# Windowed attention, MLP, global attention and slot-routed experts for a vision transformer

A Trainium2 kernel in raw Bass, and a series of changes to it. Each change is traced through the code, then its result is given.

Eight 16 by 16 images are handled as four pairs; the tensor, vector and scalar engines run body_a once per pair for windowed attention and body_b once per pair for the MLP, and later phases do full attention and the slot experts. Normalised tokens are turned by the tensor engine into PSUM bank 7, copied to xt by the scalar engine and split by the vector engine into high and low parts in xs, which product multiplies with the split weights. In body_a, 18 score units pass through PSUM banks 0 to 3 for the scores, 4 and 5 for the turned exponentials and 6 and 7 for the outputs. The vector engine takes the maxima and the reciprocals of the sums, the scalar engine the exponentials, and Pool gathers the windows and borders. Counting semaphores order all of it; some start at 1 so that the first trip's waits on the previous trip pass.

## The inputs

The reference program's inputs, by name, type and shape:

~~~text
x: float32 [8, 16, 16, 192]
L0_conv_n1_w: float32 [192]
L0_conv_n1_b: float32 [192]
L0_conv_qkv_w: float32 [192, 576]
L0_conv_qkv_b: float32 [576]
L0_conv_proj_w: float32 [192, 192]
L0_conv_proj_b: float32 [192]
L0_conv_rel_pos_h: float32 [27, 16]
L0_conv_rel_pos_w: float32 [27, 16]
L0_conv_n2_w: float32 [192]
L0_conv_n2_b: float32 [192]
L0_conv_lin1_w: float32 [192, 768]
L0_conv_lin1_b: float32 [768]
L0_conv_lin2_w: float32 [768, 192]
L0_conv_lin2_b: float32 [192]
L1_attn_W_qkv: float32 [192, 576]
L1_attn_b_qkv: float32 [576]
L1_attn_W_out: float32 [192, 192]
L1_attn_b_out: float32 [192]
L1_ffn_phi: float32 [4, 256, 192]
L1_ffn_w1: float32 [4, 192, 768]
L1_ffn_b1: float32 [4, 768]
L1_ffn_w2: float32 [4, 768, 192]
L1_ffn_b2: float32 [4, 192]
~~~

## The kernel

This version passes the check below. Parts that the changes do not touch are left out, as marked.

~~~python
from contextlib import ExitStack
import concourse.bass as bass
from concourse import mybir
P = 128
F32 = mybir.dt.float32
F32R = mybir.dt.float32r
BF16 = mybir.dt.bfloat16
ALU = mybir.AluOpType
ACT = mybir.ActivationFunctionType
AX = mybir.AxisListType
B, H, W, D = 8, 16, 16, 192
T = H * W
TT = T // P
PAIRS = B // 2
NT = 2 * TT
N = NT * P
R1 = D - P
MLP = 4 * D
MC = MLP // P
WS, NH, HD = 14, 12, 16
G, HG = 3, 4
HP = NH // 2
HALF = WS // 2
QT = HALF * WS
QR = HALF * W
EW = W - WS
EREAL = 2 * H * EW
EPAD = WS * WS - EW * EW
EKEYS = EREAL + EPAD
UH = 2
MAIN = 2 * NH // UH
UNITS = MAIN + NH // UH
OUTS = UNITS // 2
V_BANKS = 7, 6, 5
REL_BANKS = (2, 4, 5, 1), (7, 3, 6, 0)
AH, AD = 3, 64
NE, NS = 4, 256
ST = NE * NS // P
CQ, CK, CV = 0, G * P, 2 * G * P
CL1 = CV + D
CA = CL1 + MLP
CAV = CA + 3 * P
CPHI = CA + 3 * D
CW1 = CPHI + NE * NS
WALL = CW1 + NE * MLP
CHUNK = 256
N1, CQB, CKB, N2, L1B = (2 * G + n for n in (0, 4, 6, 8, 12))
E1B = L1B + MC
NCHUNK = WALL // CHUNK
QKV_CHUNKS = -(-CL1 // CHUNK)
QKV = QKV_CHUNKS * CHUNK
A_CHUNKS = CW1 // CHUNK
L2ROW = 96
VB = 7 * HD
EPS = 1e-5
NEG = -1.0e30
def build(nc, x, xe, wall0, wall1, rel, wp, w2a, w2e, bias_cols, bias_rows, b2r, c_ident, c_keys,
          c_border, c_mask, out):
    with ExitStack() as ctx:
        def sb(name, shape, dt=F32):
            return ctx.enter_context(nc.sbuf_tensor(name, shape, dt))
        def sem(name):
            return ctx.enter_context(nc.semaphore(name))
        xres = sb("xres", [P, B * TT, D])
        ws = sb("ws", [P, 4, CW1], F32R)
        with nc.sbuf_tensor("room", [P, 4 * (WALL - CW1)], F32) as room:
            pass
        wx = sb("wx", [P, 4, WALL - CW1], F32R)
        xs = sb("xs", [P, 3, N + P + 4 * QT], F32R)
        ident = sb("ident", [P, P])
        wproj = sb("wproj", [P, 2, 2, D])
        bcol = sb("bcol", [P, 48])
        brow = sb("brow", [P, 2, D])
        stage = sb("stage", [P, 2, CHUNK])
        st6 = sb("st6", [P, NT + 1, 6])
# ... lines 76 to 78 left out
        xn = sb("xn", [P, NT + 1, 256])
        xt = sb("xt", [P, 2, N + P])
        nm = sb("nm", [P, 2, HG])
        rs = sb("rs", [P, 2, HG])
        cnm = nm.rearrange("p a b -> p (a b)").rearrange("p (a b) -> p a b", b=2)
        AREA = 16640
        area = sb("area", [P, AREA])
        ps = ctx.enter_context(nc.psum_tensor("ps", [P, 8, 512], F32))
        def views(spec):
            got, at = [], 0
            for shape in spec:
                size = 1
                for n in shape:
                    size *= n
                v = area[:, at:at + size]
                if len(shape) == 2:
                    v = v.rearrange("p (a b) -> p a b", b=shape[1])
                elif len(shape) == 3:
                    v = v.rearrange("p (a b c) -> p a b c", b=shape[1], c=shape[2])
                elif len(shape) == 4:
                    v = v.rearrange("p (a b c d) -> p a b c d", b=shape[1], c=shape[2], d=shape[3])
                got.append(v)
                at += size
            assert at <= AREA, at
            return got
# ... lines 104 to 117 left out
        CAT = MC * N + MC * D
        (_, cqk, cq2, cv, _, cp, cpt, co) = views([
            (CAT,), (2, 2, N), (2, 2, N), (2 * NT, AH, AD + 1), (376,), (2, 3 * P), (2, 3 * P), (NT, D)])
        CU = 2 * AH
        CUNITS = PAIRS * CU
# ... lines 123 to 138 left out
        w_split, q_hi, q_lo = (
            sem(n) for n in ("w_split", "q_hi", "q_lo"))
        ln_mv, ln_rstd, ln_xn, ln_tr, ln_tr_e, ln_xt, ln_xt_e, ln_hi, ln_split = (
            sem(n) for n in ("ln_mv", "ln_rstd", "ln_xn", "ln_tr", "ln_tr_e", "ln_xt", "ln_xt_e", "ln_hi", "ln_split"))
        a_q, a_k, a_v, a_qraw, a_ka, a_kb, a_ve, a_kae, a_rel, a_qa = (
            sem(n) for n in ("a_q", "a_k", "a_v", "a_qraw", "a_ka", "a_kb", "a_ve", "a_kae", "a_rel", "a_qa"))
        a_qw, a_qb, a_xw, a_hi = (
            sem(n) for n in ("a_qw", "a_qb", "a_xw", "a_hi"))
        a_s, a_nm, a_p, a_t, a_pta, a_o, a_own, a_on = (
            sem(n) for n in ("a_s", "a_nm", "a_p", "a_t", "a_pta", "a_o", "a_own", "a_on"))
        o_tr, o_td, o_ta, o_proj, o_res = (
            sem(n) for n in ("o_tr", "o_td", "o_ta", "o_proj", "o_res"))
        b_h, b_gelu, b_y, b_res = (
            sem(n) for n in ("b_h", "b_gelu", "b_y", "b_res"))
# ... lines 153 to 162 left out
        mm = nc.tensor.matmul
        def product(out_, wcols, xcols, weights_moving=False):
            x0, x1, x2 = xcols
            c0, c1 = wcols
            w_ = ws[:, :, c0:c1] if c0 < CW1 else wx[:, :, c0 - CW1:c1 - CW1]
            pairs = [(w_[:, 0], x0), (w_[:, 1], x0), (w_[:, 0], x1), (w_[:, 2], x2), (w_[:, 3], x2)]
            for n, (wp_, xp_) in enumerate(pairs):
                l, r = (xp_, wp_) if weights_moving else (wp_, xp_)
                last = mm(out_, l, r, start=n == 0, stop=n == len(pairs) - 1)
            return last
        def xcols(a, b):
            return [xs[:, k, a:b] for k in range(3)]
        def scols(a, b):
            return [s[:, a:b] for s in slots]
        def loop(eng, body):
            with eng.Fori(0, PAIRS - 1) as it:
                body(it, True)
            body(PAIRS - 1, False)
        def unit(u):
            if u < MAIN:
                return QR, 2, 2 * QT, u // HP, u % HP
            return P, 1, EKEYS, None, u - MAIN
        def operands(a):
            return a % 2 * G + a // 2
        from_one = dict(pe=(a_v, a_s, b_y, d_st, d_o, d_y, o_proj), dve=(o_res, b_res, a_on, d_res, d_ye, d_ss),
                        act=(b_gelu, d_gelu, a_pta))
        def start_counts(eng, name):
            for s_ in from_one[name]:
                eng.sem_inc(s_, 1)
        def slot_cols(t, b, h):
            return t.rearrange("p (e b s) -> p e b s", e=NE, b=2)[:, 2 * h:2 * h + 2, b, :]
        gate = [sem(f"gate_{n}") for n in ("pe", "dve", "pool")]
        def gated(eng, n):
            eng.sem_inc(gate[n], 1)
        def position_terms(copy, cols, q):
            got = ps[:, REL_BANKS[cols][q], 0:384]
            got = got.rearrange("p (a y k) -> p a y k", k=4, a=2 * G) if cols else \
                got.rearrange("p (k a x) -> p a k x", k=4, a=2 * G)
            for r in range(HG):
                rows = slice(64 * (r % 2) + 32 * cols, 64 * (r % 2) + 32 * cols + 32)
                to = qs[rows, r // 2 * 2 * G:(r // 2 + 1) * 2 * G].rearrange("p a (y x) -> p a y x", x=W)
                to = to[:, :, :, 4 * q:4 * q + 4] if cols else to[:, :, 4 * q:4 * q + 4, :]
                last = copy(to, got[32 * r:32 * r + 32])
            return last
        block = ctx.enter_context(nc.Block())
        @block.sync
        def _(sp):
            sp.dma_start(xres[:, 0:NT, :], x[0:N].rearrange("(t p) d -> p t d", p=P)).then_inc(ld_x, 16)
            sp.dma_start(xedge, xe[0]).then_inc(ld_x, 16)
            for k, wall in enumerate((wall0, wall1)):
                sp.dma_start(first[:, k], wall[:, 0:QKV]).then_inc(ld_q, 16)
            for dst, src in ((ident[:], c_ident), (bcol[:], bias_cols), (brow[:], bias_rows), (kc, c_keys),
                             (kec, c_border), (pt[:, 0, 0, 0:P], c_mask)):
                sp.dma_start(dst, src).then_inc(ld_c, 16)
            sp.wait_ge(setup_pool, 3)
            for r in range(HG):
                q = slice(32 * r, 32 * r + 32)
                sp.dma_start(relt[q, :, q], rel[q]).then_inc(ld_p, 16)
            sp.dma_start(xres[:, NT:, :], x[N:].rearrange("(t p) d -> p t d", p=P)).then_inc(ld_r, 16)
            sp.dma_start(wproj[:], wp).then_inc(ld_r, 16)
# ... lines 223 to 236 left out
        def _(pool):
# ... lines 238 to 251 left out
            def split_chunk(c, k, experts=False, final=False):
# ... lines 253 to 255 left out
                if experts:
                    to, cols = wx, bass.ds(c * CHUNK - CW1, CHUNK)
                nc.gpsimd.tensor_copy(to[:, 0, cols], stage[:, 0, :]).then_inc(pool_own, 1)
                nc.gpsimd.tensor_copy(to[:, 2, cols], stage[:, 1, :]).then_inc(pool_own, 1)
                pool.wait_ge(pool_own, k + 2)
                nc.gpsimd.tensor_tensor(to[:, 1, cols], stage[:, 0, :], to[:, 0, cols].bitcast(F32), ALU.subtract)\
# ... lines 262 to 278 left out
            def body(it, nxt, chunks):
                n = 4 * per + 1
                base = it * n + k0
                pool.wait_ge(ln_split, it + 1)
                pool.wait_ge(a_v, 1 + it * 3)
                gated(pool, 2)
                for k in range(3):
                    nc.gpsimd.tensor_copy(xs[:, k, N + P:].rearrange("p (i y x) -> p i y x", i=2, x=WS),
                                          xs[:, k, 0:N].bitcast(F32).rearrange("p (i y x) -> p i y x", i=2, x=W)[:, :, 0:WS, 0:WS])\
                        .then_inc(a_xw, 1)
                pool.wait_ge(a_ka, it + 1)
                pool.wait_ge(a_kb, it * 2 + 2)
                pool.wait_ge(a_s, 1 + it * UNITS)
                gated(pool, 2)
                kf = ka.rearrange("p g i t -> p (g i) t")
                kef = kae.rearrange("p g i t -> p (g i) t")
                nc.gpsimd.tensor_copy(kef[:, :, 0:WS * EW].rearrange("p a (y x) -> p a y x", x=EW),
                                      kf[:, :, 0:WS * W].rearrange("p a (y x) -> p a y x", x=W)[:, :, :, WS:W])\
                                          .then_inc(a_kae, 1)
                nc.gpsimd.tensor_copy(kef[:, :, EREAL // 2:EREAL], kf[:, :, WS * W:T]).then_inc(a_kae, 1)
                pool.wait_ge(a_qa, it * 4 + 4)
                pool.wait_ge(a_qw, it * 4 + 4)
                gated(pool, 2)
                nc.gpsimd.tensor_copy(qb[:, :, 0:EREAL // 2].rearrange("p a (y x) -> p a y x", x=EW),
                                      qs.rearrange("p a (y x) -> p a y x", x=W)[:, :, :, WS:W]).then_inc(a_qb, 1)
                nc.gpsimd.tensor_copy(qb[:, :, EREAL // 2:EREAL], qs[:, :, WS * W:T]).then_inc(a_qb, 1)
                if nxt:
                    norm_scale(it + 1, NT + 1, base + 1)
# ... lines 307 to 337 left out
        def _(dve):
            V = nc.vector
            start_counts(dve, "dve")
            def tiles_of(n, tiles):
                return [xres[:, n * NT + j, :] for j in range(NT)] + ([xedge] if tiles > NT else [])
            def front_norm(f, n, tiles, used=()):
                front_stats(f, n, tiles)
                front_scale(f, n, tiles, range(tiles), used)
# ... lines 346 to 357 left out
            def front_scale(f, n, tiles, js, used=()):
                xt_ = tiles_of(n, tiles)
                if js[0] == 0:
                    dve.wait_ge(ln_rstd, f + 1)
                    dve.wait_ge(ln_tr, 2 * f)
                    for s_, v_ in used:
                        dve.wait_ge(s_, v_)
                for j in js:
                    V.tensor_scalar(xn[:, j, 0:D], xt_[j], mv[:, j, 0:1], rstd[:, j:j + 1], ALU.subtract, ALU.mult)
                    last = V.tensor_scalar(xn[:, j, D:256], xt_[j][:, P:D], mv[:, j, 0:1], rstd[:, j:j + 1],
                                           ALU.subtract, ALU.mult)
                if js[-1] == tiles - 1:
                    last.then_inc(ln_xn, 1)
            def front_split(f, tiles, *used, parts=(0, 1, 2)):
                c = tiles * P
                if 0 in parts:
                    dve.wait_ge(ln_xt, 2 * f + 2)
                    if tiles > NT:
                        dve.wait_ge(ln_xt_e, f + 1)
                    for s_, v_ in used:
                        dve.wait_ge(s_, v_)
                    V.tensor_copy(xs[:, 0, 0:c], xt[:, 0, 0:c])
                    V.tensor_copy(xs[:, 2, 0:c], xt[:, 1, 0:c]).then_inc(ln_hi, 1)
                if 1 in parts:
                    dve.wait_ge(ln_hi, f + 1)
                    V.tensor_tensor(xs[:, 1, 0:c], xt[:, 0, 0:c], xs[:, 0, 0:c].bitcast(F32), ALU.subtract)
                if 2 in parts:
                    V.tensor_tensor(xs[R1:P, 2, 0:c], xt[R1:P, 1, 0:c], xs[R1:P, 2, 0:c].bitcast(F32), ALU.subtract)\
                        .then_inc(ln_split, 1)
            def residual(it, banks, ready, n0, done):
                for b in range(2):
                    dve.wait_ge(ready, 2 * n0 + b + 2)
                    rows = xres[:, bass.ds(it * NT + 2 * b, 2), :]
                    V.tensor_tensor(rows, ps[:, banks[b], 0:2 * D].rearrange("p (t d) -> p t d", d=D), rows,
                                    ALU.add).then_inc(done, 1)
            def heads(v_):
                return v_.rearrange("p a (b c) -> p a b c", c=HD)[:, :, 0:5:4, :]
# ... lines 395 to 398 left out
            V.tensor_scalar(bcol[:, CQB:CQB + 2], bcol[:, CQB:CQB + 2], AD ** -0.5, None, ALU.mult)\
                .then_inc(setup_dve, 1)
            dve.wait_ge(q_hi, 1)
            V.tensor_tensor(ws[:, 1, 0:QKV], first[:, 0], ws[:, 0, 0:QKV].bitcast(F32), ALU.subtract)
            V.tensor_tensor(ws[:, 3, 0:QKV], first[:, 1], ws[:, 2, 0:QKV].bitcast(F32), ALU.subtract)\
                .then_inc(q_lo, 1)
            front_split(0, NT + 1)
            V.memset(room[:, 0:(NT + 3) * HP * VB], 0.0).then_inc(setup_dve, 1)
            dve.wait_ge(setup_dve, 2)
            for v_ in (ve, vee):
                V.memset(v_.rearrange("p t a (b c) -> p (t a) b c", c=HD)[:, :, 2:7:4, :], 1.0)
            for s in range(3):
                rows = slice(EREAL, P) if s < 2 else slice(0, P)
                V.tensor_copy(heads(vee[rows, s]), brow[rows, 0, :].rearrange("p (a b c) -> p a b c", b=2, c=HD))
            V.tensor_copy(maskb[:], pt[:, 0, 0, 0:P])
            V.tensor_copy(identb[:], ident[:]).then_inc(setup_dve, 1)
            def tokens_split(it, nxt, part):
                if part == 0:
                    dve.wait_ge(a_v, 3 * it + 4)
                    dve.wait_ge(ln_xt, 2 * it + 3)
                    V.tensor_copy(xs[:, 0, 0:N], xt[:, 0, 0:N]).then_inc(a_hi, 1)
                if part == 1:
                    dve.wait_ge(a_hi, 2 * it + 1)
                    V.tensor_tensor(xs[:, 1, 0:N], xt[:, 0, 0:N], xs[:, 0, 0:N].bitcast(F32), ALU.subtract)
                if part == 2:
                    dve.wait_ge(ln_xt, 2 * it + 4)
                    V.tensor_copy(xs[:, 2, 0:N], xt[:, 1, 0:N]).then_inc(ln_hi, 1)
                if part == 3:
                    dve.wait_ge(ln_hi, it + 2)
                    last = V.tensor_tensor(xs[R1:P, 2, 0:N], xt[R1:P, 1, 0:N], xs[R1:P, 2, 0:N].bitcast(F32), ALU.subtract)
                    if not nxt:
                        last.then_inc(ln_split, 1)
                if part == 4 and nxt:
                    dve.wait_ge(ln_xt_e, it + 2)
                    V.tensor_copy(xs[:, 0, N:N + P], xt[:, 0, N:])
                    V.tensor_copy(xs[:, 2, N:N + P], xt[:, 1, N:]).then_inc(a_hi, 1)
                    dve.wait_ge(a_hi, 2 * it + 2)
                    V.tensor_tensor(xs[:, 1, N:N + P], xt[:, 0, N:], xs[:, 0, N:N + P].bitcast(F32), ALU.subtract)
                    V.tensor_tensor(xs[R1:P, 2, N:N + P], xt[R1:P, 1, N:], xs[R1:P, 2, N:N + P].bitcast(F32), ALU.subtract)\
                        .then_inc(ln_split, 1)
            def body_a(it, nxt):
                dve.wait_ge(a_k, it * G + 1)
                for r in range(HG):
                    to = ka[64 * (r % 2):64 * (r % 2) + HD, r // 2 * G].rearrange("p i t -> p (i t)")
                    last = V.tensor_scalar(to, ps[32 * r:32 * r + HD, G, :], HD ** -0.5,
                                           bcol[32 * r:32 * r + HD, G:G + 1], ALU.mult, ALU.add)
                last.then_inc(a_ka, 1)
                for q in range(4):
                    dve.wait_ge(a_rel, it * 4 + q + 1)
                    position_terms(V.tensor_copy, 1, q).then_inc(a_qw, 1)
                for i in range(2):
                    dve.wait_ge(a_v, 1 + it * 3 + i + 1)
                    for t in range(2):
                        V.tensor_tensor(heads(ve[0:QT, 2 * i + t]),
                                        ps[0:QT, V_BANKS[i], t * D:t * D + D].rearrange("p (a b c) -> p a b c", b=2, c=HD),
                                        brow[0:QT, 0, :].rearrange("p (a b c) -> p a b c", b=2, c=HD), ALU.add)\
                                            .then_inc(a_ve, 1)
                dve.wait_ge(a_v, 1 + it * 3 + 3)
                for i in range(2):
                    V.tensor_tensor(heads(vee[0:EREAL, i]),
# ... lines 459 to 462 left out
                def sums(d):
                    dve.wait_ge(a_o, it * OUTS + d + 1)
                    n = 2 * QR if 2 * d < MAIN else P
                    V.reciprocal(den[:, d % 2, 0:n], ps[:, 6 + d % 2, 0:n]).then_inc(a_own, 1)
# ... lines 467 to 485 left out
                for u in range(UNITS + 6):
                    if u < UNITS:
                        rows, parts, keys, i, h = unit(u)
                        dve.wait_ge(a_s, 1 + base + u + 1)
                        if u >= 2:
                            dve.wait_ge(a_p, base + u - 1)
                        b0 = UH * (u % 2)
                        V.tensor_reduce(nm[0:rows, u % 2, 0:UH * parts],
                                        ps[0:rows, b0:b0 + UH, 0:parts * keys].rearrange("p h (t k) -> p h t k", k=keys),
                                        AX.X, ALU.max, negate=True).then_inc(a_nm, 1)
                    if u >= 6 and u % 2 == 0:
                        sums((u - 6) // 2)
# ... lines 498 to 502 left out
                            dve.wait_ge(ld_r, 32)
                        front_stats(*front)
                    if u == 2:
                        front_scale(*front, range(0, 3), [(ln_tr_e, it + 1)])
                    if u == 3:
                        front_scale(*front, range(3, front[2]))
                    if u in (7, 9, 11, 13, 15):
                        tokens_split(it, nxt, u // 2 - 3)
                residual(it, (6, 7), o_proj, it, o_res)
            loop(dve, body_a)
            def body_b(it, nxt):
                front_norm(it + (PAIRS + 1), it + 1 if nxt else 0, NT)
                front_split(it + (PAIRS + 1), NT, (b_h, MC * it + MC))
                residual(it, (4, 5), b_y, it, b_res)
            loop(dve, body_b)
            V.memset(cv.rearrange("p a b c -> p (a b c)"), 1.0).then_inc(setup_dve, 1)
            dve.wait_ge(setup_dve, 4)
            def front_low(f, used):
                for s_, v_ in used:
                    dve.wait_ge(s_, v_)
                dve.wait_ge(ln_xt, 2 * f + 1)
                V.tensor_tensor(xs[:, 1, 0:N], ps[:, 7, :], xs[:, 0, 0:N].bitcast(F32), ALU.subtract).then_inc(ln_hi, 1)
                dve.wait_ge(ln_xt, 2 * f + 2)
                V.tensor_tensor(xs[R1:P, 2, 0:N], ps[R1:P, 6, :], xs[R1:P, 2, 0:N].bitcast(F32), ALU.subtract)\
                    .then_inc(ln_split, 1)
            def values_out(j, b, bank):
                dve.wait_ge(c_v, 2 * j + b + 1)
                for t in range(2):
                    last = V.tensor_tensor(cv[:, j % 2 * NT + 2 * b + t, :, 0:AD],
                                           ps[:, bank, t * D:t * D + D].rearrange("p (h c) -> p h c", c=AD),
                                           brow[:, 1, :].rearrange("p (h c) -> p h c", c=AD), ALU.add)
                last.then_inc(c_ve, 1)
            def maxima(w):
                dve.wait_ge(c_s, w + 1)
                if w >= 4:
                    dve.wait_ge(c_p, w - 3)
                V.reduce_max(cnm[:, w % 4, 0:1], ps[:, w % 3, 0:P], AX.X, negate=True)
                V.reduce_max(cnm[:, w % 4, 1:2], ps[:, w % 3, P:3 * P], AX.X, negate=True).then_inc(c_nm, 1)
            def normal(w):
                it, u = divmod(w, CU)
# ... lines 543 to 551 left out
            def image_residual(it, b):
                dve.wait_ge(o_proj, 2 * (PAIRS + it) + b + 2)
                rows = xres[:, it * NT + 2 * b:it * NT + 2 * b + 2, :]
                V.tensor_tensor(rows, ps[:, 7, 0:2 * D].rearrange("p (t d) -> p t d", d=D), rows, ALU.add)\
                    .then_inc(o_res, 1)
            def front_of(j):
                return 2 * PAIRS + j, j % PAIRS, NT
# ... lines 559 to 641 left out
        def _(act):
            A = nc.scalar
            start_counts(act, "act")
            def front_turned(f, tiles, affine):
                for k in range(3 if tiles > NT else 2):
                    front_turned_part(f, affine, k)
            def front_turned_part(f, affine, k):
                def norm(k):
                    if not affine:
                        return {}
                    return dict(scale=bcol[:, affine + k:affine + k + 1], bias=bcol[:, affine + 2 + k:affine + 3 + k])
                if k == 0:
                    act.wait_ge(ln_split, f)
                if k < 2:
                    act.wait_ge(ln_tr, 2 * f + k + 1)
                    A.activation(xt[:, k, 0:N], ps[:, 7, :], ACT.Identity, **norm(k)).then_inc(ln_xt, 1)
                else:
                    act.wait_ge(ln_tr_e, f + 1)
                    for k in range(2):
                        last = A.activation(xt[:, k, N:N + P], ps[:, 7, k * P:k * P + P], ACT.Identity, **norm(k))
                    last.then_inc(ln_xt_e, 1)
            act.wait_ge(ld_q, 32)
            for k in range(2):
                last = A.copy(ws[:, 2 * k, 0:QKV], first[:, k])
            last.then_inc(q_hi, 1)
            act.wait_ge(ld_c, 16 * 6)
            A.copy(ka.rearrange("p a i t -> p (a i) t"), kc.unsqueeze(1).broadcast_to([P, 2 * HP, T]))\
                .then_inc(setup_act, 1)
            front_turned(0, NT + 1, N1)
            A.copy(kae.rearrange("p a i t -> p (a i) t"), kec.unsqueeze(1).broadcast_to([P, 2 * HP, EKEYS]))\
                .then_inc(setup_act, 1)
            act.wait_ge(setup_act, 2)
            act.wait_ge(setup_dve, 1)
            for a in range(HP):
                for r in (0, 1):
                    src = slice(32 * (2 * (a // G) + r), 32 * (2 * (a // G) + r) + HD)
                    last = A.activation(kae[64 * r:64 * r + HD, a, :, EREAL:EKEYS],
                                        kec[src, EREAL:EKEYS].unsqueeze(1).broadcast_to([HD, 2, EPAD]), ACT.Identity,
                                        bias=bcol[src, G + a % G:G + 1 + a % G])
            last.then_inc(setup_act, 1)
            def body_a(it, nxt):
                for g in range(G):
                    act.wait_ge(a_q, it * G + g + 1)
                    A.activation(qraw[:, g, :], ps[:, g, :], ACT.Identity, bias=bcol[:, g:g + 1]).then_inc(a_qraw, 1)
                for g in (1, 2):
                    act.wait_ge(a_k, it * G + g + 1)
                    for r in range(HG):
                        to = ka[64 * (r % 2):64 * (r % 2) + HD, r // 2 * G + g].rearrange("p i t -> p (i t)")
                        last = A.activation(to, ps[32 * r:32 * r + HD, G + g, :], ACT.Identity, scale=HD ** -0.5,
                                            bias=bcol[32 * r:32 * r + HD, G + g:G + g + 1])
                    last.then_inc(a_kb, 1)
                for q in range(4):
                    act.wait_ge(a_rel, it * 4 + q + 1)
                    position_terms(A.copy, 0, q).then_inc(a_qa, 1)
                base = it * UNITS
                for u in range(UNITS + 2):
                    if u >= 2:
                        v = u - 2
                        rows, parts, keys, i, h = unit(v)
                        half, wide = keys // 2, UH * parts * rows
                        act.wait_ge(a_t, base + v + 1)
                        if v >= 4:
                            act.wait_ge(a_o, it * OUTS + v // 2 - 1)
                        A.activation(pts[v % 4][0:half, :, 0:wide], ps[0:half, 4:6, 0:wide], ACT.Copy)\
                            .then_inc(a_pta, 1)
                    if u < UNITS:
                        rows, parts, keys, i, h = unit(u)
                        act.wait_ge(a_nm, base + u + 1)
                        if u >= 3:
                            act.wait_ge(a_t, base + u - 2)
                        for k in range(UH * parts):
                            c0 = k % parts * keys
                            last = A.activation(pp[0:rows, u % 3, k, 0:keys],
                                                ps[0:rows, UH * (u % 2) + k // parts, c0:c0 + keys],
                                                ACT.Exp, bias=nm[0:rows, u % 2, k:k + 1])
                        last.then_inc(a_p, 1)
                    if u in ((5, 9, 13) if nxt else (5, 9)):
                        front_turned_part(it + 1, N1 if nxt else N2, u // 4 - 1)
            loop(act, body_a)
            act.wait_ge(o_res, 1 + 2 * PAIRS)
            def body_b(it, nxt):
                act.wait_ge(b_y, 1 + it * 2)
                for m in range(MC):
                    act.wait_ge(b_h, it * MC + m + 1)
                    A.activation(hT[:, m, :], ps[:, m % 4, :], ACT.Gelu, bias=bcol[:, L1B + m:L1B + m + 1])\
                        .then_inc(b_gelu, 1)
                front_turned(it + (PAIRS + 1), NT, N2 if nxt else 0)
            loop(act, body_b)
            def keys_out(j, k, bank):
# ... lines 731 to 733 left out
                if k == 0:
                    A.activation(cqk[:, j % 2, 0, :], ps[:, bank, :], ACT.Identity, scale=AD ** -0.5,
                                 bias=bcol[:, CQB:CQB + 1]).then_inc(c_qt, 1)
                elif k == 1:
                    A.activation(cqk[:, j % 2, 1, :], ps[:, bank, :], ACT.Identity, bias=bcol[:, CKB:CKB + 1])\
# ... lines 739 to 744 left out
            def exponentials(w):
                act.wait_ge(c_nm, w + 1)
                if w >= 2:
                    act.wait_ge(c_t, w - 1)
                A.activation(cp[:, w % 2, 0:P], ps[:, w % 3, 0:P], ACT.Exp, bias=cnm[:, w % 4, 0:1])
                A.activation(cp[:, w % 2, P:3 * P], ps[:, w % 3, P:3 * P], ACT.Exp, bias=cnm[:, w % 4, 1:2])\
                    .then_inc(c_p, 1)
            def turned_out(w):
                act.wait_ge(c_t, w + 1)
                if w >= 2:
                    act.wait_ge(c_o, w - 1)
                A.activation(cpt[:, w % 2, :], ps[:, 3 + w % 2, 0:3 * P], ACT.Copy).then_inc(c_pt, 1)
            def front_high(f, k, last_v):
                if k == 0:
                    act.wait_ge(c_v, last_v)
                act.wait_ge(ln_tr, 2 * f + k + 1)
                A.activation(xs[:, 2 * k, 0:N], ps[:, 7 - k, :], ACT.Copy).then_inc(ln_xt, 1)
            def image_out(it, b):
                act.wait_ge(o_tr, 2 * it + b + 1)
                if it:
                    act.wait_ge(o_proj, 2 * (PAIRS + it - 1) + b + 2)
                A.activation(ot0[:, T * b:T * b + T], ps[:, 7, 0:T], ACT.Copy)
                A.activation(ot1[0:R1, T * b:T * b + T], ps[0:R1, 7, T:2 * T], ACT.Copy).then_inc(o_ta, 1)
# ... lines 768 to 829 left out
        def _(pe):
            tr = nc.tensor.transpose
            start_counts(pe, "pe")
            def front_turn(f, tiles):
                for k in range(3 if tiles > NT else 2):
                    front_turn_part(f, k)
            def front_turn_part(f, k, *free):
                if k == 0:
                    pe.wait_ge(ln_xn, f + 1)
                    for s_, v_ in free:
                        pe.wait_ge(s_, v_)
                pe.wait_ge(ln_xt, 2 * f + k)
                if k < 2:
                    for j in range(NT):
                        last = tr(ps[:, 7, j * P:j * P + P], xn[:, j, k * P:k * P + P], ident[:])
                    last.then_inc(ln_tr, 1)
                else:
                    for k in range(2):
                        last = tr(ps[:, 7, k * P:k * P + P], xn[:, NT, k * P:k * P + P], ident[:])
                    last.then_inc(ln_tr_e, 1)
# ... lines 850 to 862 left out
            def scores_border(u, h):
                for i in range(2):
                    for k in range(UH):
                        q = slice(64 * k, 64 * k + 64)
                        last = mm(ps[64 * i:64 * i + 64, UH * (u % 2) + k, 0:EKEYS],
                                  qb[q, 2 * operands(h) + i, :], kae[q, operands(h), i, :], start=True, stop=True)
                return last
# ... lines 870 to 881 left out
                            part = slice(64 * k, 64 * k + 64)
                            last = mm(o[:, part], vee[:, k, h + p, vc], turned[:, 0, at + 64 * k:at + 64 * k + 64],
                                      start=False, stop=False)
                return last
            def queries(g):
                product(ps[:, g, :], (CQ + g * P, CQ + g * P + P), xcols(0, N)).then_inc(a_q, 1)
            def keys_of(g):
                product(ps[:, 3 + g, :], (CK + g * P, CK + g * P + P), xcols(0, N)).then_inc(a_k, 1)
            def body_a(it, nxt):
                pe.wait_ge(o_res, 1 + it * 2)
                pe.wait_ge(a_qraw, it * G + 3)
                gated(pe, 0)
                q4 = qraw.rearrange("p g (i t) -> p (g i) t", i=2)
                for step in range(4):
                    if step == 1:
                        pe.wait_ge(a_ka, it + 1)
# ... lines 898 to 900 left out
                    if step:
                        gated(pe, 0)
                    for k in range(4):
                        at = 4 * step + k
                        for cols in range(2):
                            rows = q4.rearrange("p a (y x) -> p a y x", x=W)
                            to = ps[:, REL_BANKS[cols][step], 0:384]
                            to = to.rearrange("p (a y k) -> p k a y", k=4, a=2 * G)[:, k] if cols else \
                                to[:, 96 * k:96 * k + 96]
                            last = mm(to, relt[:, W * cols + at, :],
                                      rows[:, :, :, at] if cols else rows[:, :, at, :], start=True, stop=True)
                    last.then_inc(a_rel, 1)
                pe.wait_ge(a_xw, it * 3 + 3)
                for i in range(2):
                    pe.wait_ge(a_qw, it * 4 + 1 + 2 * i)
                    gated(pe, 0)
                    for t in range(2):
                        at = N + P + (2 * i + t) * QT
                        last = product(ps[0:QT, V_BANKS[i], t * D:t * D + D], (CV, CV + D), xcols(at, at + QT), True)
                    last.then_inc(a_v, 1)
                pe.wait_ge(a_qa, it * 4 + 3)
                gated(pe, 0)
                product(ps[:, V_BANKS[2], 0:D], (CV, CV + D), xcols(N, N + P), True).then_inc(a_v, 1)
                base = it * UNITS
                for u in range(UNITS + 4):
                    if u < UNITS:
                        rows, parts, keys, i, h = unit(u)
                        if u == 0:
                            pe.wait_ge(a_qa, it * 4 + 4)
                            pe.wait_ge(a_qw, it * 4 + 4)
                        if u >= 2:
                            pe.wait_ge(a_p, base + u - 1)
                        if u == MAIN:
                            pe.wait_ge(a_kae, it * 2 + 2)
                            pe.wait_ge(a_qb, it * 2 + 2)
                        gated(pe, 0)
                        (scores_full(u, i, h) if u < MAIN else scores_border(u, h)).then_inc(a_s, 1)
                    if 2 <= u < UNITS + 2:
                        v = u - 2
                        rows, parts, keys, i, h = unit(v)
                        half = keys // 2
                        pe.wait_ge(a_p, base + v + 1)
                        pe.wait_ge(a_pta, 1 + base + v)
                        for k in range(2):
                            for n in range(UH * parts):
                                last = tr(ps[0:half, 4 + k, n * rows:n * rows + rows],
                                          pp[0:rows, v % 3, n, k * half:k * half + half], ident[0:rows, 0:rows])
                        last.then_inc(a_t, 1)
                    if nxt and UNITS <= u < UNITS + G:
                        if u == UNITS:
                            pe.wait_ge(ln_split, it + 2)
                        queries(u - UNITS)
                    if nxt and u == UNITS + 2:
                        pe.wait_ge(a_p, base + UNITS)
                        keys_of(0)
                    if u >= 4:
                        d, n = (u - 4) // 2, (u - 4) % 2
                        if n == 0:
                            if d == 0:
                                pe.wait_ge(a_ve, it * 6 + 6)
                            pe.wait_ge(a_pta, 1 + base + 2 * d + 2)
                            if d >= 2:
                                pe.wait_ge(a_on, it * OUTS + d)
                            if d in (1, 3):
                                pe.wait_ge(ln_xt, 2 * it + 3 + d // 2)
                            if nxt and d == 5:
                                pe.wait_ge(ln_xt_e, it + 2)
                            gated(pe, 0)
                        last = values(d, n)
                        if n:
                            last.then_inc(a_o, 1)
                    if u in ((5, 9, 13) if nxt else (5, 9)):
                        if u > 5:
                            pe.wait_ge(a_on, 1 + it * OUTS + u // 2 - 2)
                        front_turn_part(it + 1, u // 4 - 1, (ln_xt_e, it + 1))
                if nxt:
                    pe.wait_ge(a_pta, 1 + base + UNITS)
                    for g in (1, 2):
                        keys_of(g)
                pe.wait_ge(a_on, 1 + it * OUTS + OUTS)
                project(0, (6, 7))
            def project(which, banks):
                for j in range(NT):
                    dst = ps[:, banks[j // 2], (j % 2) * D:(j % 2) * D + D]
                    mm(dst, ot0[:, j * P:j * P + P], wproj[:, which, 0, :], start=True, stop=False)
                    last = mm(dst, ot1[0:R1 + 1, j * P:j * P + P], wproj[0:R1 + 1, which, 1, :], start=False, stop=True)
                    if j % 2:
                        last.then_inc(o_proj, 1)
            pe.wait_ge(ln_split, 1)
            for g in range(G):
                queries(g)
            for g in range(G):
                keys_of(g)
            pe.wait_ge(setup_pool, 3)
            pe.wait_ge(setup_dve, 3)
            pe.wait_ge(setup_act, 3)
            pe.wait_ge(ld_r, 32)
            loop(pe, body_a)
            pe.wait_ge(w_split, A_CHUNKS - QKV_CHUNKS)
            pe.wait_ge(o_res, 1 + 2 * PAIRS)
            def body_b(it, nxt):
                pe.wait_ge(ln_split, it + (PAIRS + 1))
                for m in range(MC):
                    pe.wait_ge(b_gelu, 1 + it * MC + max(0, m - 3))
                    product(ps[:, m % 4, :], (CL1 + m * P, CL1 + m * P + P), xcols(0, N)).then_inc(b_h, 1)
                front_turn_part(it + (PAIRS + 1), 0)
                pe.wait_ge(ld_l2, 16)
                pe.wait_ge(b_gelu, 1 + it * MC + MC - 1)
                pe.wait_ge(b_res, 1 + it * 2)
                for j in range(NT):
                    dst = ps[:, 4 + j // 2, (j % 2) * D:(j % 2) * D + D]
                    mm(dst, ot1[L2ROW:L2ROW + 1, 0:P], wproj[L2ROW:L2ROW + 1, 0, 1, :], start=True, stop=False)
                    for m in range(MC):
                        if j == 0 and m == MC - 1:
                            pe.wait_ge(b_gelu, 1 + it * MC + MC)
                        last = mm(dst, hT[:, m, j * P:j * P + P], w2l[:, m, :], start=False, stop=m == MC - 1)
                    if j % 2:
                        last.then_inc(b_y, 1)
                    if j == 1:
                        front_turn_part(it + (PAIRS + 1), 1)
            loop(pe, body_b)
            def keys(j, k, bank):
                product(ps[:, bank, :], (CA + k * P, CA + k * P + P), xcols(0, N)).then_inc(c_qk, 1)
            def image_values(b, bank):
                for t in range(2):
                    at = (2 * b + t) * P
                    last = product(ps[:, bank, t * D:t * D + D], (CAV, CAV + D), xcols(at, at + P), True)
                last.then_inc(c_v, 1)
# ... lines 1029 to 1082 left out
            def next_turn(f, k):
                for n in range(NT):
                    last = tr(ps[:, 7 - k, n * P:n * P + P], xn[:, n, k * P:k * P + P], ident[:])
                last.then_inc(ln_tr, 1)
# ... lines 1087 to 1151 left out
                def to_slots(b, h):
                    for part in range(2):
                        for j in range(2):
                            last = mm(ps[:, 4 * h + 2 * b + part, :], xn[:, 2 * b + j, part * P:part * P + P],
                                      dd[:, b, j, 512 * h:512 * h + 512], start=j == 0, stop=j == 1)
                    last.then_inc(d_st, 1)
# ... lines 1158 to 1232 left out
INPUTS = ("x", "xe", "wall0", "wall1", "rel", "wp", "w2a", "w2e", "bias_cols", "bias_rows", "b2r", "c_ident", "c_keys",
# ... lines 1234 to 1241 left out
    def spread(w):
        out = np.zeros((w.shape[0], G, HG, 32), f)
        out[..., 0:HD] = w.reshape(-1, G, HG, HD)
        return out.reshape(w.shape[0], G * P)
# ... lines 1246 to 1275 left out
    def key(y, xx, y0=0, y1=0, x0=0, x1=0):
        got = np.zeros((2, 64), f)
        got[:, HD + y % WS] = got[:, 32 + HD + xx % WS] = 1
        got[:, 30], got[:, 31], got[:, 62], got[:, 63] = y0 * NEG, y1 * NEG, x0 * NEG, x1 * NEG
        return got.reshape(P)
    def real(y, xx):
        if y < WS and xx < WS:
            return key(y, xx)
        return key(y, xx, y0=y >= WS, y1=y < WS, x0=xx >= WS, x1=xx < WS)
# ... lines 1285 to 1299 left out
def kernel(**inputs):
# ... lines 1301 to 1304 left out
    args = {k: nc.dram_tensor("in_" + k, laid[k].shape, F32, kind="ExternalInput").ap() for k in INPUTS}
    out = nc.dram_tensor("out", (B * T, D), F32, kind="ExternalOutput").ap()
# ... lines 1307 to 1310 left out
~~~

## The check

Each version is built for the chip and then run in the instruction-level simulator with its race detector on. The run must end, and the outputs must be finite and agree with the reference within bounds. A version can fail by a data race (a PSUM bank conflict among them), a semaphore race, a deadlock, NaN or inf, wrong values, a read of memory that it has not written, or a refusal by the build. The simulator fills memory that was never written with NaN and refuses most reads of bytes that still belong to an earlier tile.

## Change 1, to the kernel above

~~~diff
--- before.py
+++ after.py
@@ -506,8 +506,8 @@
                         front_scale(*front, range(0, 3), [(ln_tr_e, it + 1)])
                     if u == 3:
                         front_scale(*front, range(3, front[2]))
-                    if u in (7, 9, 11, 13, 15):
-                        tokens_split(it, nxt, u // 2 - 3)
+                    if 15 <= u < 18:
+                        front_split(it + 1, front[2], (a_v, 3 * it + 4), parts=(u - 15,))
                 residual(it, (6, 7), o_proj, it, o_res)
             loop(dve, body_a)
             def body_b(it, nxt):
~~~

The change drops the five tokens_split calls from the vector engine's body_a and calls front_split for the next front instead, one part each at u 15, 16 and 17. Two things are to be checked: whether every reader of the old xs contents has finished once a_v reaches 3 * it + 4, and whether ln_xt and ln_xt_e can reach front_split's thresholds while the vector engine waits at u 15.

`a_v` starts at 1 through start_counts and gains three per pair from the value products, so 3 * it + 4 marks the last of them. The pair's query and key products stand earlier on the tensor engine, and the Trainium skill ("TensorE: Matmul & The Clock Gate") states that matmuls complete in program order. The Pool copies out of xs columns 0 to N are finished too, because `pe.wait_ge(a_xw, it * 3 + 3)` precedes the value products. Every reader of the old contents is done.

With f = it + 1, front_split asks for `ln_xt` 2 * it + 4 and, with five tiles, `ln_xt_e` it + 2. The turns stand at u 5, 9 and 13. The scalar engine needs `a_nm` up to base + 14 to pass them, and the vector engine has raised base + 16 before it waits. The tensor engine needs `a_on` 9 * it + 5 at u 13; part 4 of tokens_split waited for `ln_xt_e` it + 2 at this same u 15, so those increments lie ahead of it. `ln_hi` and `ln_split` still rise once per front; `ln_split` now rises at u 17, where the vector engine's waits ask for nothing past the tensor engine's u 17, and that engine first waits for it at u 18.

Verdict: it passes the check.

Result: the version passed the check.

## Change 2, on top of change 1

~~~diff
--- before.py
+++ after.py
@@ -195,14 +195,12 @@
         def gated(eng, n):
             eng.sem_inc(gate[n], 1)
         def position_terms(copy, cols, q):
-            got = ps[:, REL_BANKS[cols][q], 0:384]
-            got = got.rearrange("p (a y k) -> p a y k", k=4, a=2 * G) if cols else \
-                got.rearrange("p (k a x) -> p a k x", k=4, a=2 * G)
+            got = ps[:, REL_BANKS[cols][q], 0:384].rearrange("p (k a x) -> p a k x", k=4, a=2 * G)
             for r in range(HG):
                 rows = slice(64 * (r % 2) + 32 * cols, 64 * (r % 2) + 32 * cols + 32)
                 to = qs[rows, r // 2 * 2 * G:(r // 2 + 1) * 2 * G].rearrange("p a (y x) -> p a y x", x=W)
-                to = to[:, :, :, 4 * q:4 * q + 4] if cols else to[:, :, 4 * q:4 * q + 4, :]
-                last = copy(to, got[32 * r:32 * r + 32])
+                to = to.rearrange("p a y x -> p a x y") if cols else to
+                last = copy(to[:, :, 4 * q:4 * q + 4, :], got[32 * r:32 * r + 32])
             return last
         block = ctx.enter_context(nc.Block())
         @block.sync
@@ -412,30 +410,6 @@
                 V.tensor_copy(heads(vee[rows, s]), brow[rows, 0, :].rearrange("p (a b c) -> p a b c", b=2, c=HD))
             V.tensor_copy(maskb[:], pt[:, 0, 0, 0:P])
             V.tensor_copy(identb[:], ident[:]).then_inc(setup_dve, 1)
-            def tokens_split(it, nxt, part):
-                if part == 0:
-                    dve.wait_ge(a_v, 3 * it + 4)
-                    dve.wait_ge(ln_xt, 2 * it + 3)
-                    V.tensor_copy(xs[:, 0, 0:N], xt[:, 0, 0:N]).then_inc(a_hi, 1)
-                if part == 1:
-                    dve.wait_ge(a_hi, 2 * it + 1)
-                    V.tensor_tensor(xs[:, 1, 0:N], xt[:, 0, 0:N], xs[:, 0, 0:N].bitcast(F32), ALU.subtract)
-                if part == 2:
-                    dve.wait_ge(ln_xt, 2 * it + 4)
-                    V.tensor_copy(xs[:, 2, 0:N], xt[:, 1, 0:N]).then_inc(ln_hi, 1)
-                if part == 3:
-                    dve.wait_ge(ln_hi, it + 2)
-                    last = V.tensor_tensor(xs[R1:P, 2, 0:N], xt[R1:P, 1, 0:N], xs[R1:P, 2, 0:N].bitcast(F32), ALU.subtract)
-                    if not nxt:
-                        last.then_inc(ln_split, 1)
-                if part == 4 and nxt:
-                    dve.wait_ge(ln_xt_e, it + 2)
-                    V.tensor_copy(xs[:, 0, N:N + P], xt[:, 0, N:])
-                    V.tensor_copy(xs[:, 2, N:N + P], xt[:, 1, N:]).then_inc(a_hi, 1)
-                    dve.wait_ge(a_hi, 2 * it + 2)
-                    V.tensor_tensor(xs[:, 1, N:N + P], xt[:, 0, N:], xs[:, 0, N:N + P].bitcast(F32), ALU.subtract)
-                    V.tensor_tensor(xs[R1:P, 2, N:N + P], xt[R1:P, 1, N:], xs[R1:P, 2, N:N + P].bitcast(F32), ALU.subtract)\
-                        .then_inc(ln_split, 1)
             def body_a(it, nxt):
                 dve.wait_ge(a_k, it * G + 1)
                 for r in range(HG):
@@ -885,9 +859,9 @@
                 return last
             def queries(g):
                 product(ps[:, g, :], (CQ + g * P, CQ + g * P + P), xcols(0, N)).then_inc(a_q, 1)
-            def keys_of(g):
-                product(ps[:, 3 + g, :], (CK + g * P, CK + g * P + P), xcols(0, N)).then_inc(a_k, 1)
             def body_a(it, nxt):
+                for g in range(G):
+                    product(ps[:, 3 + g, :], (CK + g * P, CK + g * P + P), xcols(0, N)).then_inc(a_k, 1)
                 pe.wait_ge(o_res, 1 + it * 2)
                 pe.wait_ge(a_qraw, it * G + 3)
                 gated(pe, 0)
@@ -904,10 +878,7 @@
                         at = 4 * step + k
                         for cols in range(2):
                             rows = q4.rearrange("p a (y x) -> p a y x", x=W)
-                            to = ps[:, REL_BANKS[cols][step], 0:384]
-                            to = to.rearrange("p (a y k) -> p k a y", k=4, a=2 * G)[:, k] if cols else \
-                                to[:, 96 * k:96 * k + 96]
-                            last = mm(to, relt[:, W * cols + at, :],
+                            last = mm(ps[:, REL_BANKS[cols][step], 96 * k:96 * k + 96], relt[:, W * cols + at, :],
                                       rows[:, :, :, at] if cols else rows[:, :, at, :], start=True, stop=True)
                     last.then_inc(a_rel, 1)
                 pe.wait_ge(a_xw, it * 3 + 3)
@@ -950,9 +921,6 @@
                         if u == UNITS:
                             pe.wait_ge(ln_split, it + 2)
                         queries(u - UNITS)
-                    if nxt and u == UNITS + 2:
-                        pe.wait_ge(a_p, base + UNITS)
-                        keys_of(0)
                     if u >= 4:
                         d, n = (u - 4) // 2, (u - 4) % 2
                         if n == 0:
@@ -973,10 +941,6 @@
                         if u > 5:
                             pe.wait_ge(a_on, 1 + it * OUTS + u // 2 - 2)
                         front_turn_part(it + 1, u // 4 - 1, (ln_xt_e, it + 1))
-                if nxt:
-                    pe.wait_ge(a_pta, 1 + base + UNITS)
-                    for g in (1, 2):
-                        keys_of(g)
                 pe.wait_ge(a_on, 1 + it * OUTS + OUTS)
                 project(0, (6, 7))
             def project(which, banks):
@@ -989,8 +953,6 @@
             pe.wait_ge(ln_split, 1)
             for g in range(G):
                 queries(g)
-            for g in range(G):
-                keys_of(g)
             pe.wait_ge(setup_pool, 3)
             pe.wait_ge(setup_dve, 3)
             pe.wait_ge(setup_act, 3)
~~~

The change stores both kinds of position terms in PSUM in one order, moves the key products to the top of the tensor engine's body_a, and deletes tokens_split and keys_of. Two things are to be checked: whether position_terms puts each column term at the place in qs that its matmul computed, and whether banks 3 to 5 have no pending reader when the key products write them.

For a column term `rows[:, :, :, at]` streams six values of a and, inside each, sixteen of y. Column 96 * k + 16 * a + y of the bank therefore holds the term for x = 4 * step + k. position_terms reads the bank as "p (k a x) -> p a k x", where the last axis is y, and writes through "p a y x -> p a x y" cut at 4 * q to 4 * q + 4, which is token 16 * y + 4 * q + k. With q equal to step, each column term lands at its own token; row terms use the unpermuted view.

The key products write banks 3, 4 and 5. Bank 3 last held the scores of unit 17, and at u 19 the tensor engine waits for `a_p` base + 18, whose exponentials had waited for the maxima. Banks 4 and 5 last held that unit's transposes; at u 20 it waits for `a_pta` 1 + base + 18, all 18 copies. On the first trip only banks 0 to 2 and 7 were used. `a_k` still gains three per trip, raised ahead of every wait in body_a, so no circle forms.

Verdict: it passes the check.

Result: the version passed the check.

## Change 3, to the kernel above

~~~diff
--- before.py
+++ after.py
@@ -286,6 +286,7 @@
                     nc.gpsimd.tensor_copy(xs[:, k, N + P:].rearrange("p (i y x) -> p i y x", i=2, x=WS),
                                           xs[:, k, 0:N].bitcast(F32).rearrange("p (i y x) -> p i y x", i=2, x=W)[:, :, 0:WS, 0:WS])\
                         .then_inc(a_xw, 1)
+                pool.wait_ge(setup_act, 2)
                 pool.wait_ge(a_ka, it + 1)
                 pool.wait_ge(a_kb, it * 2 + 2)
                 pool.wait_ge(a_s, 1 + it * UNITS)
@@ -402,8 +403,9 @@
             V.tensor_tensor(ws[:, 1, 0:QKV], first[:, 0], ws[:, 0, 0:QKV].bitcast(F32), ALU.subtract)
             V.tensor_tensor(ws[:, 3, 0:QKV], first[:, 1], ws[:, 2, 0:QKV].bitcast(F32), ALU.subtract)\
                 .then_inc(q_lo, 1)
+            V.memset(room[:, 0:NT * HP * VB], 0.0)
             front_split(0, NT + 1)
-            V.memset(room[:, 0:(NT + 3) * HP * VB], 0.0).then_inc(setup_dve, 1)
+            V.memset(room[:, NT * HP * VB:(NT + 3) * HP * VB], 0.0).then_inc(setup_dve, 1)
             dve.wait_ge(setup_dve, 2)
             for v_ in (ve, vee):
                 V.memset(v_.rearrange("p t a (b c) -> p (t a) b c", c=HD)[:, :, 2:7:4, :], 1.0)
@@ -437,6 +439,7 @@
                     V.tensor_tensor(xs[R1:P, 2, N:N + P], xt[R1:P, 1, N:], xs[R1:P, 2, N:N + P].bitcast(F32), ALU.subtract)\
                         .then_inc(ln_split, 1)
             def body_a(it, nxt):
+                dve.wait_ge(setup_act, 1)
                 dve.wait_ge(a_k, it * G + 1)
                 for r in range(HG):
                     to = ka[64 * (r % 2):64 * (r % 2) + HD, r // 2 * G].rearrange("p i t -> p (i t)")
@@ -665,24 +668,23 @@
                 last = A.copy(ws[:, 2 * k, 0:QKV], first[:, k])
             last.then_inc(q_hi, 1)
             act.wait_ge(ld_c, 16 * 6)
+            front_turned(0, NT + 1, N1)
             A.copy(ka.rearrange("p a i t -> p (a i) t"), kc.unsqueeze(1).broadcast_to([P, 2 * HP, T]))\
                 .then_inc(setup_act, 1)
-            front_turned(0, NT + 1, N1)
-            A.copy(kae.rearrange("p a i t -> p (a i) t"), kec.unsqueeze(1).broadcast_to([P, 2 * HP, EKEYS]))\
-                .then_inc(setup_act, 1)
-            act.wait_ge(setup_act, 2)
             act.wait_ge(setup_dve, 1)
-            for a in range(HP):
-                for r in (0, 1):
-                    src = slice(32 * (2 * (a // G) + r), 32 * (2 * (a // G) + r) + HD)
-                    last = A.activation(kae[64 * r:64 * r + HD, a, :, EREAL:EKEYS],
-                                        kec[src, EREAL:EKEYS].unsqueeze(1).broadcast_to([HD, 2, EPAD]), ACT.Identity,
-                                        bias=bcol[src, G + a % G:G + 1 + a % G])
-            last.then_inc(setup_act, 1)
-            def body_a(it, nxt):
+            def border_pads(n):
+                a, r = n // 2, n % 2
+                src = slice(32 * (2 * (a // G) + r), 32 * (2 * (a // G) + r) + HD)
+                return A.activation(kae[64 * r:64 * r + HD, a, :, EREAL:EKEYS],
+                                    kec[src, EREAL:EKEYS].unsqueeze(1).broadcast_to([HD, 2, EPAD]), ACT.Identity,
+                                    bias=bcol[src, G + a % G:G + 1 + a % G])
+            def body_a(it, nxt, first=False):
                 for g in range(G):
                     act.wait_ge(a_q, it * G + g + 1)
                     A.activation(qraw[:, g, :], ps[:, g, :], ACT.Identity, bias=bcol[:, g:g + 1]).then_inc(a_qraw, 1)
+                if first:
+                    A.copy(kae.rearrange("p a i t -> p (a i) t"), kec.unsqueeze(1).broadcast_to([P, 2 * HP, EKEYS]))\
+                        .then_inc(setup_act, 1)
                 for g in (1, 2):
                     act.wait_ge(a_k, it * G + g + 1)
                     for r in range(HG):
@@ -715,9 +717,18 @@
                                                 ps[0:rows, UH * (u % 2) + k // parts, c0:c0 + keys],
                                                 ACT.Exp, bias=nm[0:rows, u % 2, k:k + 1])
                         last.then_inc(a_p, 1)
+                    if first and u < 2 * HP:
+                        if u == 0:
+                            act.wait_ge(setup_act, 2)
+                        last = border_pads(u)
+                        if u == 2 * HP - 1:
+                            last.then_inc(setup_act, 1)
                     if u in ((5, 9, 13) if nxt else (5, 9)):
                         front_turned_part(it + 1, N1 if nxt else N2, u // 4 - 1)
-            loop(act, body_a)
+            body_a(0, True, True)
+            with act.Fori(1, PAIRS - 1) as it:
+                body_a(it, True)
+            body_a(PAIRS - 1, False)
             act.wait_ge(o_res, 1 + 2 * PAIRS)
             def body_b(it, nxt):
                 act.wait_ge(b_y, 1 + it * 2)
@@ -931,6 +942,7 @@
                         if u >= 2:
                             pe.wait_ge(a_p, base + u - 1)
                         if u == MAIN:
+                            pe.wait_ge(setup_act, 3)
                             pe.wait_ge(a_kae, it * 2 + 2)
                             pe.wait_ge(a_qb, it * 2 + 2)
                         gated(pe, 0)
@@ -993,7 +1005,7 @@
                 keys_of(g)
             pe.wait_ge(setup_pool, 3)
             pe.wait_ge(setup_dve, 3)
-            pe.wait_ge(setup_act, 3)
+            pe.wait_ge(setup_act, 1)
             pe.wait_ge(ld_r, 32)
             loop(pe, body_a)
             pe.wait_ge(w_split, A_CHUNKS - QKV_CHUNKS)
~~~

The change moves the kae fill and its border pads into the scalar engine's first body_a, clears room in two pieces, and redistributes the setup_act waits. Two things are to be checked: whether the setup copy into ka is ordered before the scalar engine's own writes to ka in the first body_a, and whether kec keeps its loaded values until the last border_pads call.

The scalar engine's setup now runs front_turned, then the copy of kc over all twelve blocks of ka, which raises `setup_act` to 1, then `act.wait_ge(setup_dve, 1)`. Its first body_a waits for `a_q` 1 to 3, writes qraw, fills kae and, after `a_k` 2, writes index 1 of ka's six groups, which is blocks 2 and 3 of the twelve, counted from 0. It waits on `setup_act` nowhere between those two writes of ka. `a_k` carries no such order: the tensor engine issues the keys before its own `pe.wait_ge(setup_act, 1)`, behind `ln_split` 1, which leads back through front_split to `ln_xt_e`, raised ahead of the copy.

These two writes of ka are a data race. The Trainium skill ("ScalarE: Activation LUTs") gives adjacent ACTIVATEs an overlap of about 93 ns, and the kae fill between streams 3072 elements, so that overlap alone would not reach from one write to the other; the check's rule is broken all the same.

border_pads reads kec at u 0 to 11. The `pts` copy at u 3 waits for `a_t` 2, which reaches back, through `a_pta` 2, to the `pts` copy at u 2, so border_pads(2), issued after that copy, is uncovered if kec shares those bytes; where kec lies is not printed. The ka write precedes unit 0 and is met first.

Verdict: it fails with a data race.

Result: the version failed with a data race.

~~~text
RaceCondition: Single-core race (core 0)
WRITE(area) without proper synchronization with prior op WRITE(area) which is Activation instruction #7, but this WRITE is only synchronized with Activation instructions through #6.
Prior Instruction I-2105 : ACT TensorCopy out=[dt.float32@area_set+3840:[[16640, 128], [1, 3072]]] in=[dt.float32@area_set+13568:[[16640, 128], [0, 12], [1, 256]]]  update:S[setup_act]++1
Current Instruction I-2115 : ACT Activation wait:S[a_k]>=2 out=[dt.float32@area_set+4352:[[16640, 16], [1, 512]]] in=[dt.float32@ps_set+2048:[[4096, 16], [1, 512]], dt.float32@bcol_set+4:[[48, 16], [1, 1]], 0.25, 0] func=ActivationFunctionType.Identity 
~~~
